# Gated graph attention layer followed by multi-head masked attention over nodes

A Trainium2 kernel in raw Bass, and a series of changes to it. Each change is traced through the code, then its result is given.

`layer0` walks eight blocks of 256 nodes, two per `Turn`, in a software pipeline in which the tensor, scalar, vector and gpsimd engines run the same step numbers, each at its own lags. The tensor engine transposes adjacency into `bank[4]` to `bank[7]` and accumulates high/low split products into `bank[0]` to `bank[3]`. The scalar engine rounds the high parts, takes Exp and copies finished banks into `pg` and `ph`, while the vector engine forms edge scores, low parts and the gated, normalised epilogue. Gpsimd forms `et_lo` and adds adjacency into the bias that the sync engine stores for `layer1`, which then runs attention head by head. Semaphore counts such as `g_done`, `mixed` and `in_small` order every hand-over between engines and DMA queues.

## The inputs

The reference program's inputs, by name, type and shape:

~~~text
x: float32 [2048, 256]
adj: float32 [2048, 2048]
L0_gnn_W_sa: float32 [256, 256]
L0_gnn_a_sa: float32 [1, 512]
L0_gnn_W_gcnb: float32 [256, 256]
L0_gnn_b_gcnb: float32 [256]
L0_gnn_Wa: float32 [1, 512]
L0_gnn_ba: float32 [1]
L0_gnn_Wb: float32 [1, 512]
L0_gnn_bb: float32 [1]
L1_gnn_Wq: float32 [256, 2048]
L1_gnn_Wk: float32 [256, 2048]
L1_gnn_Wv: float32 [256, 2048]
L1_gnn_Wout: float32 [2048, 256]
~~~

## The kernel

This version passes the check below. Parts that the changes do not touch are left out, as marked.

~~~python
import concourse.bass as bass
from concourse import mybir
from contextlib import ExitStack
P = 128
BANK = 512
BIG = float(2 ** 100)
REF_MASK = -1.0e6
LOWEST = -3.0e38
def gnn_two_layers(nc, x, adj, w_sa, a_sa, w_gcnb, b_gcnb, wa, ba, wb, bb, wq, wk, wv, wout, out):
    f32, f32r = mybir.dt.float32, mybir.dt.float32r
    ALU, ACT, AX = mybir.AluOpType, mybir.ActivationFunctionType, mybir.AxisListType
    N, D = x.shape
    HEADS = wq.shape[1] // D
    C = HEADS
    R = N // C
    KT = D // P
    RC = R // P
    NT = N // P
    QCH = N // BANK
    LN_EPS = 1e-5
    bias_d = nc.dram_tensor("bias_scratch", (NT, P, N), f32, kind="Internal").ap()
    x1_d = nc.dram_tensor("x1_scratch", (P, NT * D), f32, kind="Internal").ap()
    x1t_d = nc.dram_tensor("x1t_scratch", (P, KT, N), f32, kind="Internal").ap()
    whole = ExitStack()
    with whole:
        bank = [whole.enter_context(nc.psum_tensor(f"bank{i}", [P, BANK], f32)) for i in range(8)]
        def keep(name, shape, dt=f32):
            return whole.enter_context(nc.sbuf_tensor(name, shape, dt))
# ... lines 29 to 32 left out
def layer0(nc, g):
    f32, f32r, ALU, ACT = g["f32"], g["f32r"], g["ALU"], g["ACT"]
    N, D, C, RC, KT, NT, QCH = (g[k] for k in ("N", "D", "C", "RC", "KT", "NT", "QCH"))
    bank, ident, masked_count = g["bank"], g["ident"], g["masked_count"]
    GW = D + 2
    HW = D + 1
    RING = 4
    JP = NT // 2
    TURN = 2 * JP
    IB = RC * P
    ADDS = 4
    LEAST = -8872.0
    LINKS = 14
    ctx = ExitStack()
    with ctx:
        def sb(name, shape, dt=f32):
            return ctx.enter_context(nc.sbuf_tensor("l0_" + name, shape, dt))
        def sem(name):
            return ctx.enter_context(nc.semaphore("l0_" + name))
# ... lines 52 to 96 left out
        XT_SLOTS = KT * RC * 2
# ... lines 98 to 100 left out
        SLOTS = GATE0 + 1
        slot_bank = [bank[4 + i % 4] for i in range(SLOTS)]
        def xt_order():
            return [(kt, rc, ch) for rc in range(RC) for ch in range(2) for kt in range(KT)]
        def xt_dst(t, kt, rc, ch):
            v = t[:, kt, rc * P * C:(rc + 1) * P * C].rearrange("x (p c) -> x c p", c=C)
            return v[:, 4 * ch:4 * ch + 4, :]
        class Turn:
            def __init__(self, kind, it):
                self.kind, self.it = kind, it
            def live(self, back):
                return {"first": back >= 0, "loop": True, "drain": back < 0}[self.kind]
            def step(self, s, lag):
                return s - lag if self.live(s - lag) else None
            def block(self, s, at):
                b, m = divmod(s - at, JP)
                return b if m == 0 and self.live(b) else None
            def n(self, per_step, k):
                return self.it * (per_step * TURN) + k
            def blocks(self, per_block, k):
                return self.it * (per_block * 2) + k
        def turns(eng, body):
            body(Turn("first", 0), TURN)
            with eng.Fori(1, C // 2) as it:
                body(Turn("loop", it), TURN)
            body(Turn("drain", C // 2), JP + 3)
        def wait(eng, s, value):
            if not (isinstance(value, int) and value <= 0):
                eng.wait_ge(s, value)
        block = ctx.enter_context(nc.Block())
        @block.sync
        def _(sp):
            xv = g["x"].rearrange("(rc p c) d -> p rc c d", rc=RC, p=P)
            for i in (0, 2):
                rc, ch = divmod(i, 2)
                sp.dma_start(xn[:, rc, 4 * ch:4 * ch + 4, :], xv[:, rc, 4 * ch:4 * ch + 4, :]).then_inc(in_x[i], 16)
            sp.dma_start(proj[:, :, 0:D], g["w_gcnb"].rearrange("(k p) n -> p k n", p=P)).then_inc(in_w, 16)
            sp.dma_start(proj[:, :, GW:GW + D], g["w_sa"].rearrange("(k p) n -> p k n", p=P)).then_inc(in_w, 16)
            sp.wait_ge(in_w, 32)
            sp.wait_ge(in_small, 128)
            sp.dma_start(adj_n[0][:], adj_v[0]).then_inc(adj_in[0], 16)
            sp.dma_start(adj_n[1][:], adj_v[1]).then_inc(adj_in[1], 16)
            def store(c, tile, rc):
                sp.wait_ge(bias_added, c * (ADDS * RC) + ADDS * (rc + 1))
                sp.sem_inc(sp_tick)
                sp.dma_start(g["bias_d"][tile].rearrange("o p n -> (o p) n"),
                             bias_t[rc][:].rearrange("p c r -> p (c r)")).then_inc(bias_stored[rc], 16)
            with sp.Fori(0, C // 2 - 1) as it:
                for par in range(2):
                    for rc in range(RC):
                        store(it * 2 + par, bass.ds(it * 4 + par * RC + rc, 1), rc)
                    sp.wait_ge(t_full, it * TURN + (par + 1) * JP)
                    sp.sem_inc(sp_tick)
                    sp.dma_start(adj_n[par][:], adj_v[bass.ds(it * 2 + 2 + par, 1)].rearrange(
# ... lines 155 to 162 left out
            sp.wait_ge(stored, 32)
            for rc in range(RC):
                sp.wait_ge(bias_stored[rc], 16 * C)
        @block.gpsimd
        def _(pool):
            nc.gpsimd.memset(ident[:], 0.0).then_inc(ident_ready, 1)
            pool.wait_ge(ident_ready, 1)
            nc.gpsimd.affine_select(out=ident[:], in_=ident[:], compare_op=ALU.not_equal, fill=1.0, base=0,
                                    pattern=[[-1, P]], channel_multiplier=1).then_inc(ident_ready, 1)
            def body(turn, steps):
                for s in range(steps):
                    if (e := turn.step(s, 2)) is not None:
                        wait(pool, et_hi_ready, turn.n(1, e + 1))
                        wait(pool, h_done, turn.n(1, e + 1 - RING))
                        nc.gpsimd.tensor_tensor(et_lo[e % RING][:], edge[e % RING][:], et_hi[e % RING][:].bitcast(f32),
                                                ALU.subtract).then_inc(et_lo_ready, 1)
                    part, rc = s % ADDS, s // ADDS % RC
                    rc = 1 - rc
                    if (c := turn.block(s, ADDS * (rc + 1) + part)) is not None:
                        wait(pool, counted, turn.blocks(RC, c * RC + rc + 1))
                        cols = slice(C // ADDS * part, C // ADDS * (part + 1))
                        src = adj_n[c % 2][:, rc, :].rearrange("p (r c) -> p c r", c=C)[:, cols, :]
                        nc.gpsimd.tensor_tensor(bias_t[rc][:, cols, :], bias_t[rc][:, cols, :], src, ALU.add).then_inc(bias_added, 1)
            turns(pool, body)
        @block.tensor
        def _(pe):
            pe.wait_ge(ident_ready, 2)
            slot = 0
            def take():
                nonlocal slot
                if slot >= 4:
                    pe.wait_ge(slot_free, slot - 3)
                slot += 1
                return slot_bank[slot - 1]
            for kt, rc, ch in xt_order():
                pe.wait_ge(in_x[2 * rc + ch], 16)
                b = take()
                for i in range(4):
                    last = nc.tensor.transpose(b[:, i * P:(i + 1) * P], xn[:, rc, 4 * ch + i, kt * P:(kt + 1) * P], ident[:])
                last.then_inc(slot_full, 1)
            pe.wait_ge(slot_free, XT_SLOTS)
            pe.wait_ge(in_w, 32)
            pe.wait_ge(in_small, 128)
            pe.wait_ge(wl_ready, 4)
            for j in range(NT):
                for o, w in ((0, GW), (GW, HW)):
# ... lines 209 to 212 left out
                    last.then_inc(slot_full, 1)
            pe.wait_ge(wl_done, KT)
            for q in range(QCH):
                b = take()
# ... lines 217 to 226 left out
            last.then_inc(slot_full, 1)
            pe.wait_ge(slot_free, SLOTS)
            def products(s, acc, t_hi, t_lo, m_hi, m_lo, done):
                jp = s % JP
                for jj in range(2):
                    j = 2 * jp + jj
                    for rc in range(RC):
                        o, rows = bank[acc + rc][:, 0:GW], slice(rc * P, (rc + 1) * P)
                        first, end = jp == 0 and jj == 0, jp == JP - 1 and jj == 1
                        nc.tensor.matmul(o, t_hi[s % RING][:, jj, rows], m_hi[:, j, :], start=first, stop=False)
                        nc.tensor.matmul(o, t_hi[s % RING][:, jj, rows], m_lo[:, j, :], start=False, stop=False)
                        last = nc.tensor.matmul(o, t_lo[s % RING][:, jj, rows], m_hi[:, j, :], start=False, stop=end)
                last.then_inc(done, 1)
            def body(turn, steps):
                for s in range(steps):
                    if (t := turn.step(s, 0)) is not None:
                        par, jp = divmod(t, JP)
                        if jp == 0:
                            pe.wait_ge(adj_in[par], turn.it * 16 + 16)
                        wait(pe, e_masked, turn.n(1, t - 3))
                        for jj in range(2):
                            for rc in range(RC):
                                j = 2 * jp + jj
                                last = nc.tensor.transpose(bank[4 + t % 4][:, (jj * RC + rc) * P:(jj * RC + rc + 1) * P],
                                                           adj_n[par][:, rc, j * P:(j + 1) * P], ident[:])
                        last.then_inc(t_full, 1)
                    if (t := turn.step(s, 4)) is not None:
                        wait(pe, et_lo_ready, turn.n(1, t + 1))
                        if t % JP == 0:
                            wait(pe, ph_copied, turn.blocks(1, t // JP))
                        products(t, 2, et_hi, et_lo, h_hi, h_lo, h_done)
                    if (t := turn.step(s, 2)) is not None:
                        wait(pe, at_lo_ready, turn.n(1, t + 1))
                        if t % JP == 0:
                            wait(pe, pg_copied, turn.blocks(1, t // JP))
                        products(t, 0, at_hi, at_lo, g_hi, g_lo, g_done)
            turns(pe, body)
            pe.wait_ge(x1_ready, C)
            for n, (kt, rc, ch) in enumerate(xt_order()):
                for i in range(4):
                    last = nc.tensor.transpose(bank[n][:, i * P:(i + 1) * P], xn[:, rc, 4 * ch + i, kt * P:(kt + 1) * P], ident[:])
                last.then_inc(x1t_full, 1)
        @block.scalar
        def _(act):
            xv = g["x"].rearrange("(rc p c) d -> p rc c d", rc=RC, p=P)
            for i in (1, 3):
                rc, ch = divmod(i, 2)
                act.dma_start(xn[:, rc, 4 * ch:4 * ch + 4, :], xv[:, rc, 4 * ch:4 * ch + 4, :]).then_inc(in_x[i], 16)
            act.dma_start(a_bc, g["a_sa"].partition_broadcast(P)).then_inc(in_small, 16)
            for i, w in enumerate((g["wa"], g["wb"])):
                col = w.rearrange("o (s k p) -> p s k o", s=2, p=P)
                act.dma_start(proj[:, :, D + i:D + i + 1], col[:, 0], allow_slow_non_contiguous=True).then_inc(in_small, 16)
                act.dma_start(gate_x[:, :, i:i + 1], col[:, 1], allow_slow_non_contiguous=True).then_inc(in_small, 16)
            act.dma_start(b_bc[:], g["b_gcnb"].partition_broadcast(P)).then_inc(in_small, 16)
            for i, b in enumerate((g["ba"], g["bb"])):
                act.dma_start(gate_b[:, i:i + 1], b.partition_broadcast(P)).then_inc(in_small, 16)
            for s in range(PROJ0, LEFT0):
                j, which = divmod(s - PROJ0, 2)
                act.wait_ge(slot_full, s + 1)
                if which == 0:
                    nc.scalar.copy(g_hi[:, j, :], slot_bank[s][:, 0:GW]).then_inc(slot_hi, 1)
                else:
                    nc.scalar.copy(h_hi[:, j, 0:D], slot_bank[s][:, 0:D]).then_inc(slot_hi, 1)
            def body(turn, steps):
                def mixed_at(c, k):
                    return turn.blocks(LINKS, c * LINKS + k)
                for s in range(steps):
                    if (c := turn.block(s, 10)) is not None:
                        act.wait_ge(g_done, turn.n(1, (c + 1) * JP))
                        wait(act, mixed, mixed_at(c - 1, 8))
                        nc.scalar.copy(pg[:, 0, :], bank[0][:, 0:GW])
                        nc.scalar.copy(pg[:, 1, :], bank[1][:, 0:GW]).then_inc(pg_copied, 1)
                    if (c := turn.block(s, 12)) is not None:
                        act.wait_ge(h_done, turn.n(1, (c + 1) * JP))
                        nc.scalar.copy(ph[:, 0, :], bank[2][:, 0:GW])
                        nc.scalar.copy(ph[:, 1, :], bank[3][:, 0:GW]).then_inc(ph_copied, 1)
                    if (e := turn.step(s, 0)) is not None:
                        act.wait_ge(leaky_ready, turn.n(1, e + 1))
                        nc.scalar.activation(edge[e % RING][:], edge[e % RING][:], ACT.Exp, scale=-1.0).then_inc(exp_ready, 1)
                    if (t := turn.step(s, 0)) is not None:
                        act.wait_ge(t_full, turn.n(1, t + 1))
                        wait(act, g_done, turn.n(1, t + 1 - RING))
                        nc.scalar.copy(at_hi[t % RING][:], bank[4 + t % 4][:].rearrange("p (j i) -> p j i", j=2)).then_inc(at_hi_ready, 1)
                    if (e := turn.step(s, 2)) is not None:
                        act.wait_ge(e_masked, turn.n(1, e + 1))
                        wait(act, h_done, turn.n(1, e + 1 - RING))
                        nc.scalar.copy(et_hi[e % RING][:], edge[e % RING][:]).then_inc(et_hi_ready, 1)
                    for rc, at in ((0, 3), (1, 7)):
                        if (c := turn.block(s, at)) is not None:
                            act.wait_ge(mask_ready, turn.blocks(RC, c * RC + rc + 1))
                            tile = turn.it * (2 * RC) + c * RC + rc
                            nc.scalar.activation(count_junk[:], bias_t[rc][:].rearrange("p c r -> p (c r)"), ACT.Copy, scale=-1.0 / BIG,
                                                 accum_out=masked_count[:, bass.ds(tile, 1)]).then_inc(counted, 1)
                            act.wait_ge(counted, turn.blocks(RC, c * RC + rc + 1))
                    if (c := turn.block(s, 13)) is not None:
                        act.wait_ge(mixed, mixed_at(c, 1))
                        nc.scalar.activation(gates[:, 1], gates[:, 0], ACT.Tanh, scale=0.5).then_inc(gate_tanh, 1)
                    if (c := turn.block(s, 15)) is not None:
                        act.wait_ge(mixed, mixed_at(c, 8))
                        nc.scalar.activation(mix[:, 1], mix[:, 0], ACT.Tanh, scale=0.5).then_inc(mix_tanh, 1)
                    if (c := turn.block(s, 17)) is not None:
                        act.wait_ge(mixed, mixed_at(c, 13))
                        nc.scalar.activation(rstd[:, 1, :], rstd[:, 0, :], ACT.Sqrt).then_inc(std_ready, 1)
            turns(act, body)
            for n in range(0, XT_SLOTS, 2):
                act.wait_ge(x1t_full, n + 1)
                nc.scalar.copy(xt_dst(xt, *xt_order()[n]), bank[n][:].rearrange("x (c p) -> x c p", c=4)).then_inc(x1t_ready, 1)
        @block.vector
        def _(dve):
# ... lines 336 to 339 left out
            for s, (kt, rc, ch) in enumerate(xt_order()):
                dve.wait_ge(slot_full, s + 1)
                nc.vector.tensor_copy(xt_dst(xt, kt, rc, ch), slot_bank[s][:].rearrange("x (c p) -> x c p", c=4)).then_inc(slot_free, 1)
            dve.wait_ge(in_w, 32)
            dve.wait_ge(in_small, 128)
            for kt in range(KT):
                for o, dst in ((0, wl[:, kt, :]), (D, proj[:, kt, GW + D:GW + D + 1])):
# ... lines 347 to 351 left out
            for s in range(PROJ0, LEFT0):
                j, which = divmod(s - PROJ0, 2)
                dve.wait_ge(slot_hi, s - PROJ0 + 1)
                if which == 0:
                    nc.vector.tensor_tensor(g_lo[:, j, :], slot_bank[s][:, 0:GW], g_hi[:, j, :].bitcast(f32), ALU.subtract).then_inc(slot_free, 1)
                else:
                    nc.vector.tensor_copy(s_right[:, j:j + 1], slot_bank[s][:, D:D + 1])
# ... lines 359 to 366 left out
            nc.vector.tensor_tensor(gate_xi[:, :, :], slot_bank[SLOTS - 1][:, 0:2 * NT].rearrange("p (t o) -> p t o", o=2),
                                    gate_b[:].rearrange("p (u o) -> p u o", u=1).broadcast_to((P, NT, 2)), ALU.add).then_inc(slot_free, 1)
            dve.wait_ge(slot_free, SLOTS)
            def body(turn, steps):
                def leaky(t):
                    par, jp = divmod(t, JP)
                    r = t % RING
                    wait(dve, et_lo_ready, turn.n(1, t + 1 - RING))
                    for jj in range(2):
                        j = 2 * jp + jj
                        row = s_left[:, bass.ds(turn.it * 2 + par, 1)].rearrange("x o r p -> x (o r p)")
                        last = nc.vector.tensor_scalar(edge[r][:, jj, :], row, s_right[:, j:j + 1], LEAST, ALU.add, ALU.max)
                    last.then_inc(z_ready, 1)
                    dve.wait_ge(z_ready, turn.n(1, t + 1))
                    nc.vector.scalar_tensor_tensor(out=edge[r][:], in0=edge[r][:], scalar=0.01, in1=edge[r][:],
                                                   op0=ALU.mult, op1=ALU.max).then_inc(leaky_ready, 1)
                def transposed(t):
                    r, tr = t % RING, bank[4 + t % 4][:].rearrange("p (j i) -> p j i", j=2)
                    dve.wait_ge(at_hi_ready, turn.n(1, t + 1))
                    nc.vector.tensor_tensor(at_lo[r][:], tr, at_hi[r][:].bitcast(f32), ALU.subtract).then_inc(at_lo_ready, 1)
                    dve.wait_ge(exp_ready, turn.n(1, t + 1))
                    nc.vector.scalar_tensor_tensor(out=edge[r][:], in0=tr, scalar=0.0, in1=edge[r][:],
                                                   op0=ALU.not_equal, op1=ALU.mult).then_inc(e_masked, 1)
                def mask(c, rc):
                    dve.wait_ge(adj_in[c % 2], turn.it * 16 + 16)
                    wait(dve, bias_stored[rc], turn.blocks(16, 16 * c))
                    src = adj_n[c % 2][:, rc, :].rearrange("p (r c) -> p c r", c=C)
                    nc.vector.tensor_scalar(bias_t[rc][:], src, 0.0, -BIG, ALU.is_equal, ALU.mult).then_inc(mask_ready, 1)
                def epilogue(c, part):
                    made = {0: 0, 1: 4, 2: 8, 3: 13}[part]
                    t0 = turn.it * 4 + c * 2
                    def link(ins):
                        nonlocal made
                        made += 1
                        ins.then_inc(mixed, 1)
                        dve.wait_ge(mixed, turn.blocks(LINKS, c * LINKS + made))
                    if part == 0:
                        dve.wait_ge(pg_copied, turn.blocks(1, c + 1))
                        dve.wait_ge(ph_copied, turn.blocks(1, c + 1))
                        link(nc.vector.tensor_tensor(gates[:, 0], pg[:, :, D:D + 2], gate_xi[:, bass.ds(t0, 2), :], ALU.add))
                        link(nc.vector.tensor_tensor(mix[:, 0], pg[:, :, 0:D], b_bc[:].rearrange("p (u d) -> p u d", u=1).broadcast_to((P, RC, D)), ALU.add))
                        link(nc.vector.tensor_scalar(den[:, 0, :].rearrange("p (r o) -> p r o", o=1), ph[:, :, D:D + 1], 1e-5, None, ALU.add))
                        link(nc.vector.reciprocal(den[:, 1, :], den[:, 0, :]))
                    if part == 1:
                        dve.wait_ge(gate_tanh, turn.blocks(1, c + 1))
                        link(nc.vector.tensor_scalar(gates[:, 2], gates[:, 1], 0.5, 0.5, ALU.mult, ALU.add))
                        link(nc.vector.tensor_tensor(gates[:, 0, :, 0:1], gates[:, 2, :, 0:1], den[:, 1, :].rearrange("p (r o) -> p r o", o=1), ALU.mult))
                        for rc in range(RC):
                            last = nc.vector.tensor_scalar(ph[:, rc, 0:D], ph[:, rc, 0:D], gates[:, 0, rc, 0:1], None, ALU.mult)
                        link(last)
                        for rc in range(RC):
                            last = nc.vector.scalar_tensor_tensor(out=mix[:, 0, rc, :], in0=mix[:, 0, rc, :], scalar=gates[:, 2, rc, 1:2],
                                                                  in1=ph[:, rc, 0:D], op0=ALU.mult, op1=ALU.add)
                        link(last)
                    if part == 2:
                        dve.wait_ge(mix_tanh, turn.blocks(1, c + 1))
                        link(nc.vector.tensor_scalar(mix[:, 1], mix[:, 1], 0.5, 0.5, ALU.mult, ALU.add))
                        xc = xn[:, :, bass.ds(turn.it * 2 + c, 1), :].rearrange("p r o d -> p r (o d)")
                        link(nc.vector.tensor_tensor(mix[:, 0], mix[:, 1], xc, ALU.add))
                        dve.sem_inc(dve_tick)
                        for rc in range(RC):
                            last = nc.vector.bn_stats(stats[:, rc, :], mix[:, 0, rc, :])
                        link(last)
                        dve.sem_inc(dve_tick)
                        for rc in range(RC):
                            last = nc.vector.bn_aggr(moments[:, rc, :], stats[:, rc, :])
                        link(last)
                        link(nc.vector.tensor_scalar(rstd[:, 0, :].rearrange("p (r o) -> p r o", o=1), moments[:, :, 1:2], g["LN_EPS"], None, ALU.add))
                    if part == 3:
                        dve.wait_ge(std_ready, turn.blocks(1, c + 1))
                        link(nc.vector.reciprocal(rstd[:, 2, :], rstd[:, 1, :]))
                        for rc in range(RC):
                            row = xn[:, rc, bass.ds(turn.it * 2 + c, 1), :].rearrange("p o d -> p (o d)")
                            last = nc.vector.tensor_scalar(row, mix[:, 0, rc, :], moments[:, rc, 0:1], rstd[:, 2, rc:rc + 1],
                                                           ALU.subtract, ALU.mult)
                        last.then_inc(x1_ready, 1)
                        assert made == LINKS
                for s in range(steps):
                    if (t := turn.step(s, 0)) is not None:
                        leaky(t)
                    if (t := turn.step(s, 1)) is not None:
                        transposed(t)
                    for rc, at in ((0, 2), (1, 6)):
                        if (c := turn.block(s, at)) is not None:
                            mask(c, rc)
                    for part in range(4):
                        if (c := turn.block(s, 12 + 2 * part)) is not None:
                            epilogue(c, part)
            turns(dve, body)
            for n in range(1, XT_SLOTS, 2):
                dve.wait_ge(x1t_full, n + 1)
                nc.vector.tensor_copy(xt_dst(xt, *xt_order()[n]), bank[n][:].rearrange("x (c p) -> x c p", c=4)).then_inc(x1t_ready, 1)
def layer1(nc, g):
    f32, f32r, ALU, ACT, AX = g["f32"], g["f32r"], g["ALU"], g["ACT"], g["AX"]
    N, D, HEADS, C, R, RC, KT, NT = (g[k] for k in ("N", "D", "HEADS", "C", "R", "RC", "KT", "NT"))
    bank, ident, masked_count = g["bank"], g["ident"], g["masked_count"]
    NB = N // BANK
    TPB = BANK // P
    QCH = N // BANK
    CH = D * C // BANK
    PROBS = TPB + 1
    RING = 3
    HALF_SCALE = D ** -0.5 / 2
    PROJ = 2 * CH
    SLOTS_H = 3 * PROJ + NT * QCH + NB * TPB // 2
    SPLITS_H = 3 * CH
    ctx = ExitStack()
    with ctx:
        def sb(name, shape, dt=f32):
            return ctx.enter_context(nc.sbuf_tensor("l1_" + name, shape, dt))
        def sem(name):
            return ctx.enter_context(nc.semaphore("l1_" + name))
# ... lines 479 to 511 left out
        class Walk:
            PER_HEAD = dict(slot=SLOTS_H, proj=3 * PROJ, split=SPLITS_H, used=SPLITS_H, rows=1, head=1, tile=NT, block=NB, pt=NB * NT)
            def __init__(self):
                self.n = dict.fromkeys(self.PER_HEAD, 0)
                self.it = None
                self.out_slot = 0
            def at(self, what, k=0):
                here = self.n[what] + k
                return here if self.it is None else self.it * self.PER_HEAD[what] + here
            def past(self, what, k=1):
                self.n[what] += k
# ... lines 523 to 571 left out
        def last_part(do):
            do.lead(NB - 1)
            do.attend(NB - 1)
            do.project_out(NB - 1)
        WEIGHTS = ["k"] * CH + ["q"] * 2 + ["v"] * CH + ["q"] * 2
        CHUNK = list(range(CH)) + [0, 1] + list(range(CH)) + [2, 3]
        src_of = {"k": g["wk"], "q": g["wq"], "v": g["wv"]}
        block = ctx.enter_context(nc.Block())
        @block.gpsimd
        def _(pool):
            def load_w(i, h):
                v = src_of[WEIGHTS[i]].rearrange("(k p) n -> p k n", p=P)
                if h is None:
                    if i >= 2:
                        pool.wait_ge(w_split, i - 1)
                else:
                    pool.wait_ge(w_split, h * SPLITS_H + i - 1)
                    pool.sem_inc(pool_tick)
                pool.dma_start(w_raw[i % 2][:], v[:, :, CHUNK[i] * BANK:(CHUNK[i] + 1) * BANK]).then_inc(w_in[i % 2], 16)
            pool.dma_start(xh_raw[:], g["x1t_d"][:, :, 0:R]).then_inc(x_in, 16)
            load_w(0, None)
            load_w(1, None)
            pool.dma_start(wo_raw[:], g["wout"][0:D, :].rearrange("(k p) n -> p k n", p=P)).then_inc(wo_in, 16)
            for i in range(2, SPLITS_H):
                load_w(i, None)
            with pool.Fori(1, HEADS) as h:
                pool.wait_ge(xh_split, h)
                pool.sem_inc(pool_tick)
                pool.dma_start(xh_raw[:], g["x1t_d"][:, :, bass.ds(h * R, R)]).then_inc(x_in, 16)
                load_w(0, h)
                load_w(1, h)
                pool.wait_ge(wo_split, h)
                pool.sem_inc(pool_tick)
                pool.dma_start(wo_raw[:], g["wout"][bass.ds(h * D, D), :].rearrange("(k p) n -> p k n", p=P)).then_inc(wo_in, 16)
                for i in range(2, SPLITS_H):
                    load_w(i, h)
            pool.wait_ge(xh_split, HEADS)
            pool.dma_start(xh_raw[:], g["x1t_d"][:, :, 0:R]).then_inc(x_in, 16)
            for i in range(2):
                pool.wait_ge(w_split, HEADS * SPLITS_H + i - 1)
                pool.dma_start(w_raw[i][:], src_of["k"].rearrange("(k p) n -> p k n", p=P)[:, :, i * BANK:(i + 1) * BANK]).then_inc(w_in[i], 16)
            pool.wait_ge(x_in, 16 * (HEADS + 1))
        @block.sync
        def _(sp):
# ... lines 616 to 631 left out
        @block.tensor
        def _(pe):
            w = Walk()
            def take():
                if w.it is not None or w.n["slot"] >= 4:
                    pe.wait_ge(slot_free, w.at("slot", -3))
                b = bank[w.n["slot"] % 4]
                w.past("slot")
                return b
            def three(o, a_hi, a_lo, b_hi, b_lo, start, stop):
                nc.tensor.matmul(o, a_hi, b_hi, start=start, stop=False)
                nc.tensor.matmul(o, a_hi, b_lo, start=False, stop=False)
                return nc.tensor.matmul(o, a_lo, b_hi, start=False, stop=stop)
            class Do:
                def rows(self):
                    pass
                def split(self):
                    pass
                def out_weights(self):
                    self.wo_lag = 0
                def project(self, which, j):
                    if which == "k" and j == 0:
                        w.past("head")
                        pe.wait_ge(xh_split, w.at("head"))
                        self.wo_lag = -1
                    wh, wl = w_hi[w.n["used"] % 2], w_lo[w.n["used"] % 2]
                    w.past("used")
                    pe.wait_ge(w_split, w.at("used"))
                    for i in range(2):
                        b = take()
# ... lines 662 to 674 left out
                def scores(self, nb, t):
                    if t == 0:
                        pe.wait_ge(slot_free, w.at("slot", self.q_slot - w.n["slot"]))
                    for q in range(QCH):
                        if t == 0 and nb > 0 and q == QCH - 1:
                            self.lead(nb - 1)
                        b = take()
                        for k in range(KT):
                            rows, keys = slice(t * P, (t + 1) * P), slice(q * BANK, (q + 1) * BANK)
                            last = three(b[:], qt_hi[:, k, rows], qt_lo[:, k, rows], kt_hi[:, k, keys], kt_lo[:, k, keys], k == 0, k == KT - 1)
                        last.then_inc(slot_full, 1)
                def transposes(self, nb, k):
                    if w.it is not None or w.n["pt"] >= 2:
                        pe.wait_ge(pt_split, w.at("pt", -1))
                    for t in range(TPB):
                        last = nc.tensor.transpose(bank[4 + k % 2][:, t * P:(t + 1) * P],
                                                   probs[:, (nb * TPB + t) % PROBS, k * P:(k + 1) * P], ident[:])
                    last.then_inc(pt_full, 1)
                    w.past("pt")
                def lead(self, nb):
                    w.past("block")
                    pe.wait_ge(probs_ready, w.at("block") * TPB)
                    self.transposes(nb, 0)
                    self.transposes(nb, 1)
                def attend(self, nb):
                    for k in range(NT):
                        if k + 2 < NT:
                            self.transposes(nb, k + 2)
                        behind = min(k + 3, NT)
                        pe.wait_ge(pt_split, w.at("pt", k + 1 - behind))
                        if k == 0 and (w.it is not None or w.n["block"] > 1):
                            pe.wait_ge(ot_split, w.at("block", -1))
                        ph, pl = pt_hi[(nb * NT + k) % RING], pt_lo[(nb * NT + k) % RING]
                        for d in range(KT):
# ... lines 709 to 711 left out
                def project_out(self, nb):
                    pe.wait_ge(ot_split, w.at("block"))
                    pe.wait_ge(wo_split, w.at("head", self.wo_lag))
                    for pair in range(TPB // 2):
                        b = take()
                        for i in range(2):
                            t = 2 * pair + i
                            for k in range(KT):
                                rows = slice(t * P, (t + 1) * P)
                                last = three(b[:, i * D:(i + 1) * D], ot_hi[:, k, rows], ot_lo[:, k, rows], wo_hi[:, k, :], wo_lo[:, k, :],
                                             k == 0, k == KT - 1)
                        last.then_inc(slot_full, 1)
# ... lines 724 to 726 left out
        def _(act):
            w = Walk()
            class Do:
                def split(self):
                    i = w.n["split"]
                    w.past("split")
                    loads = 16 * (i // 2 + 1)
                    act.wait_ge(w_in[i % 2], loads if w.it is None else w.it * (8 * SPLITS_H) + loads)
                    if w.it is not None or w.n["slot"]:
                        act.wait_ge(slot_full, w.at("slot"))
                    nc.scalar.copy(w_hi[i % 2][:], w_raw[i % 2][:]).then_inc(w_hi_ready, 1)
                    self.exponentials_left()
                def rows(self):
                    w.past("rows")
                    act.wait_ge(x_in, 16 * w.at("rows"))
                    if w.it is not None or w.n["slot"]:
                        act.wait_ge(slot_full, w.at("slot"))
                    nc.scalar.copy(xh_hi[:], xh_raw[:]).then_inc(xh_hi_ready, 1)
                def out_weights(self):
                    w.past("head")
                    act.wait_ge(wo_in, 16 * w.at("head"))
                    if w.it is not None:
                        act.wait_ge(slot_full, w.at("slot"))
                    nc.scalar.copy(wo_hi[:], wo_raw[:]).then_inc(wo_hi_ready, 1)
                def project(self, which, j):
                    for i in range(2):
# ... lines 753 to 756 left out
                        if which == "k":
                            nc.scalar.copy(kt_hi[:, i, j * BANK:(j + 1) * BANK], b[:]).then_inc(slot_hi, 1)
                        elif which == "q":
                            nc.scalar.mul(qt_hi[:, i, :], b[:], HALF_SCALE).then_inc(slot_hi, 1)
                        else:
                            dst = v_hi[:, 4 * j:4 * j + 4, :].rearrange("p (c r) d -> p r c d", r=RC)[:, i]
                            nc.scalar.copy(dst, b[:].rearrange("p (c d) -> p c d", c=2)).then_inc(slot_hi, 1)
                pending = None
                late = None
                def exponentials_left(self):
                    if self.late:
                        self.exponentials(*self.late)
                        self.late = None
                def scores(self, nb, t):
                    w.past("slot", QCH)
                    w.past("tile")
                    if t == 0 and nb > 0:
                        self.lead(nb - 1)
                        self.pending = (nb, t, w.at("tile"))
                    elif t == TPB - 1:
                        self.late = (nb, t, w.at("tile"))
                    else:
                        self.exponentials(nb, t, w.at("tile"))
                def exponentials(self, nb, t, tile):
                    n = nb * TPB + t
                    p = probs[:, n % PROBS, :]
                    act.wait_ge(scores_ready, tile)
                    nc.scalar.activation(p, p, ACT.Exp, bias=exp_bias[:, n:n + 1], scale=2.0, accum_out=den[:, n:n + 1]).then_inc(probs_ready, 1)
                def transposed(self, nb, k):
                    w.past("pt")
                    act.wait_ge(pt_full, w.at("pt"))
                    if w.it is not None or w.n["pt"] > RING:
                        act.wait_ge(pt_used, w.at("pt", -RING))
                    nc.scalar.copy(pt_hi[(nb * NT + k) % RING][:], bank[4 + k % 2][:]).then_inc(pt_hi_ready, 1)
                def lead(self, nb):
                    w.past("block")
                    self.transposed(nb, 0)
                    self.transposed(nb, 1)
# ... lines 795 to 808 left out
                def project_out(self, nb):
                    self.exponentials_left()
                    w.past("slot", TPB // 2)
                    w.out_slot = w.n["slot"]
# ... lines 813 to 821 left out
                def lo(self, dst, src, hi):
                    return nc.vector.tensor_tensor(dst, src, hi.bitcast(f32), ALU.subtract)
                def split(self):
                    i = w.n["split"]
                    w.past("split")
                    dve.wait_ge(w_hi_ready, w.at("split"))
                    self.lo(w_lo[i % 2][:], w_raw[i % 2][:], w_hi[i % 2][:]).then_inc(w_split, 1)
                def rows(self):
                    w.past("rows")
                    dve.wait_ge(xh_hi_ready, w.at("rows"))
                    self.lo(xh_lo[:], xh_raw[:], xh_hi[:]).then_inc(xh_split, 1)
                def out_weights(self):
                    w.past("head")
                    dve.wait_ge(wo_hi_ready, w.at("head"))
                    self.lo(wo_lo[:], wo_raw[:], wo_hi[:]).then_inc(wo_split, 1)
                    if w.it is None:
                        nc.vector.memset(y[:], 0.0)
# ... lines 839 to 851 left out
                            def part(t):
                                return t[:, 4 * j:4 * j + 4, :].rearrange("p (c r) d -> p r c d", r=RC)[:, i]
# ... lines 854 to 879 left out
                def bias_loads(self, n):
                    k = 16 * ((w.n["tile"] - 1) // NT) * (NT // 2) + 16 * (n // 2 + 1)
                    return k if w.it is None else w.it * (8 * NT) + k
                def transposed(self, nb, k):
                    w.past("pt")
                    r = (nb * NT + k) % RING
                    dve.wait_ge(pt_hi_ready, w.at("pt"))
                    self.lo(pt_lo[r][:], bank[4 + k % 2][:], pt_hi[r][:]).then_inc(pt_split, 1)
                def lead(self, nb):
                    w.past("block")
                    self.transposed(nb, 0)
                    self.transposed(nb, 1)
# ... lines 892 to 905 left out
                def project_out(self, nb):
                    dve.wait_ge(den_step, w.at("block") * 3)
                    for pair in range(TPB // 2):
                        b = bank[w.n["slot"] % 4]
                        w.past("slot")
                        dve.wait_ge(slot_full, w.at("slot"))
                        for i in range(2):
                            n = nb * TPB + 2 * pair + i
                            last = nc.vector.scalar_tensor_tensor(out=y[:, n, :], in0=b[:, i * D:(i + 1) * D], scalar=rden[:, n:n + 1],
                                                                  in1=y[:, n, :], op0=ALU.mult, op1=ALU.add)
                        last.then_inc(slot_free, 1)
# ... lines 917 to 948 left out
_INS = ["x", "adj", "L0_gnn_W_sa", "L0_gnn_a_sa", "L0_gnn_W_gcnb", "L0_gnn_b_gcnb", "L0_gnn_Wa", "L0_gnn_ba",
        "L0_gnn_Wb", "L0_gnn_bb", "L1_gnn_Wq", "L1_gnn_Wk", "L1_gnn_Wv", "L1_gnn_Wout"]
def kernel(**inputs):
# ... lines 952 to 957 left out
    for name in _INS:
        a = _np.ascontiguousarray(inputs[name])
        arrays[f"in_{name}_dram"] = a
        args.append(nc.dram_tensor(f"in_{name}_dram", a.shape, _mybir.dt.from_np(a.dtype), kind="ExternalInput").ap())
    args.append(nc.dram_tensor("out_0_dram", (2048, 256), _mybir.dt.float32, kind="ExternalOutput").ap())
# ... lines 963 to 966 left out
~~~

## The check

Each version is built for the chip and then run in the instruction-level simulator with its race detector on. The run must end, and the outputs must be finite and agree with the reference within bounds. A version can fail by a data race (a PSUM bank conflict among them), a semaphore race, a deadlock, NaN or inf, wrong values, a read of memory that it has not written, or a refusal by the build. The simulator fills memory that was never written with NaN and refuses most reads of bytes that still belong to an earlier tile.

## Change 1, to the kernel above

~~~diff
--- before.py
+++ after.py
@@ -318,6 +318,15 @@
                             nc.scalar.activation(count_junk[:], bias_t[rc][:].rearrange("p c r -> p (c r)"), ACT.Copy, scale=-1.0 / BIG,
                                                  accum_out=masked_count[:, bass.ds(tile, 1)]).then_inc(counted, 1)
                             act.wait_ge(counted, turn.blocks(RC, c * RC + rc + 1))
+                    if (c := turn.block(s, 9)) is not None:
+                        act.wait_ge(g_done, turn.n(1, (c + 1) * JP))
+                        wait(act, mixed, mixed_at(c - 1, 8))
+                        nc.scalar.copy(pg[:, 0, :], bank[0][:, 0:GW])
+                        nc.scalar.copy(pg[:, 1, :], bank[1][:, 0:GW]).then_inc(pg_copied, 1)
+                    if (c := turn.block(s, 11)) is not None:
+                        act.wait_ge(h_done, turn.n(1, (c + 1) * JP))
+                        nc.scalar.copy(ph[:, 0, :], bank[2][:, 0:GW])
+                        nc.scalar.copy(ph[:, 1, :], bank[3][:, 0:GW]).then_inc(ph_copied, 1)
                     if (c := turn.block(s, 13)) is not None:
                         act.wait_ge(mixed, mixed_at(c, 1))
                         nc.scalar.activation(gates[:, 1], gates[:, 0], ACT.Tanh, scale=0.5).then_inc(gate_tanh, 1)
@@ -393,7 +402,7 @@
                     src = adj_n[c % 2][:, rc, :].rearrange("p (r c) -> p c r", c=C)
                     nc.vector.tensor_scalar(bias_t[rc][:], src, 0.0, -BIG, ALU.is_equal, ALU.mult).then_inc(mask_ready, 1)
                 def epilogue(c, part):
-                    made = {0: 0, 1: 4, 2: 8, 3: 13}[part]
+                    made = {0: 0, 1: 4, 2: 8, 3: 10, 4: 13}[part]
                     t0 = turn.it * 4 + c * 2
                     def link(ins):
                         nonlocal made
@@ -423,7 +432,7 @@
                         link(nc.vector.tensor_scalar(mix[:, 1], mix[:, 1], 0.5, 0.5, ALU.mult, ALU.add))
                         xc = xn[:, :, bass.ds(turn.it * 2 + c, 1), :].rearrange("p r o d -> p r (o d)")
                         link(nc.vector.tensor_tensor(mix[:, 0], mix[:, 1], xc, ALU.add))
-                        dve.sem_inc(dve_tick)
+                    if part == 3:
                         for rc in range(RC):
                             last = nc.vector.bn_stats(stats[:, rc, :], mix[:, 0, rc, :])
                         link(last)
@@ -432,7 +441,7 @@
                             last = nc.vector.bn_aggr(moments[:, rc, :], stats[:, rc, :])
                         link(last)
                         link(nc.vector.tensor_scalar(rstd[:, 0, :].rearrange("p (r o) -> p r o", o=1), moments[:, :, 1:2], g["LN_EPS"], None, ALU.add))
-                    if part == 3:
+                    if part == 4:
                         dve.wait_ge(std_ready, turn.blocks(1, c + 1))
                         link(nc.vector.reciprocal(rstd[:, 2, :], rstd[:, 1, :]))
                         for rc in range(RC):
@@ -449,8 +458,8 @@
                     for rc, at in ((0, 2), (1, 6)):
                         if (c := turn.block(s, at)) is not None:
                             mask(c, rc)
-                    for part in range(4):
-                        if (c := turn.block(s, 12 + 2 * part)) is not None:
+                    for part, at in enumerate((12, 13, 15, 16, 18)):
+                        if (c := turn.block(s, at)) is not None:
                             epilogue(c, part)
             turns(dve, body)
             for n in range(1, XT_SLOTS, 2):
~~~

The change adds scalar-engine copies of `pg` and `ph` at offsets 9 and 11 beside those at 10 and 12, and splits `epilogue` into five parts at 12, 13, 15, 16 and 18, with one `dve_tick` increment removed. Two things are to be checked: whether the `made` values keep `mixed` in step with its waits, and whether `pg_copied` and `ph_copied` release `bank[0]` to `bank[3]` only after every read.

Part 0 makes links 1 to 4, part 1 makes 5 to 8, part 2 makes 9 and 10, part 3 makes 11 to 13 and part 4 makes 14. The starts 0, 4, 8, 10 and 13 therefore fit `LINKS`. `link` waits after each write, so the removed `dve_tick` takes no order away, and `mixed` stays in step.

In the first turn the scalar engine copies `bank[0]` into `pg[:, 0, :]` at `s` = 9 for block 0, and the lines at offset 10 do it again for the same block. The second copy waits for `g_done` at 8; its `mixed` value is -14 + 8 = -6, which `wait` skips. `g_done` reaches 8 through matmuls fed by scalar copies up to step 7, so nothing awaited covers the copy of step 9. Two writes of `pg` stand unordered.

`pg_copied` also counts twice per block. At `t` = 8 `products` passes its wait for 1 and can rewrite `bank[0]` under the second copy's read, which would harm a chip. The `pg` overlap is met first, because that rewrite needs the count to cross engines.

Verdict: it fails with a data race.

Result: the version failed with a data race.

~~~text
RaceCondition: Single-core race (core 0)
WRITE(l0_pg) without proper synchronization with prior op WRITE(l0_pg) which is Activation instruction #73, but this WRITE is only synchronized with Activation instructions through #66.
Prior Instruction I-1803 : ACT TensorCopy wait:S[l0_g_done]>=8 out=[dt.float32@l0_pg_set:[[516, 128], [1, 258]]] in=[dt.float32@bank0_set:[[512, 128], [1, 258]]] 
Current Instruction I-1806 : ACT TensorCopy wait:S[l0_g_done]>=8 out=[dt.float32@l0_pg_set:[[516, 128], [1, 258]]] in=[dt.float32@bank0_set:[[512, 128], [1, 258]]] 
~~~

## Change 2, to the kernel above

~~~diff
--- before.py
+++ after.py
@@ -321,7 +321,7 @@
                     if (c := turn.block(s, 13)) is not None:
                         act.wait_ge(mixed, mixed_at(c, 1))
                         nc.scalar.activation(gates[:, 1], gates[:, 0], ACT.Tanh, scale=0.5).then_inc(gate_tanh, 1)
-                    if (c := turn.block(s, 15)) is not None:
+                    if (c := turn.block(s, 14)) is not None:
                         act.wait_ge(mixed, mixed_at(c, 8))
                         nc.scalar.activation(mix[:, 1], mix[:, 0], ACT.Tanh, scale=0.5).then_inc(mix_tanh, 1)
                     if (c := turn.block(s, 17)) is not None:
@@ -393,7 +393,7 @@
                     src = adj_n[c % 2][:, rc, :].rearrange("p (r c) -> p c r", c=C)
                     nc.vector.tensor_scalar(bias_t[rc][:], src, 0.0, -BIG, ALU.is_equal, ALU.mult).then_inc(mask_ready, 1)
                 def epilogue(c, part):
-                    made = {0: 0, 1: 4, 2: 8, 3: 13}[part]
+                    made = {0: 0, 1: 4, 2: 8, 3: 10, 4: 13}[part]
                     t0 = turn.it * 4 + c * 2
                     def link(ins):
                         nonlocal made
@@ -423,7 +423,7 @@
                         link(nc.vector.tensor_scalar(mix[:, 1], mix[:, 1], 0.5, 0.5, ALU.mult, ALU.add))
                         xc = xn[:, :, bass.ds(turn.it * 2 + c, 1), :].rearrange("p r o d -> p r (o d)")
                         link(nc.vector.tensor_tensor(mix[:, 0], mix[:, 1], xc, ALU.add))
-                        dve.sem_inc(dve_tick)
+                    if part == 3:
                         for rc in range(RC):
                             last = nc.vector.bn_stats(stats[:, rc, :], mix[:, 0, rc, :])
                         link(last)
@@ -432,7 +432,7 @@
                             last = nc.vector.bn_aggr(moments[:, rc, :], stats[:, rc, :])
                         link(last)
                         link(nc.vector.tensor_scalar(rstd[:, 0, :].rearrange("p (r o) -> p r o", o=1), moments[:, :, 1:2], g["LN_EPS"], None, ALU.add))
-                    if part == 3:
+                    if part == 4:
                         dve.wait_ge(std_ready, turn.blocks(1, c + 1))
                         link(nc.vector.reciprocal(rstd[:, 2, :], rstd[:, 1, :]))
                         for rc in range(RC):
@@ -449,8 +449,8 @@
                     for rc, at in ((0, 2), (1, 6)):
                         if (c := turn.block(s, at)) is not None:
                             mask(c, rc)
-                    for part in range(4):
-                        if (c := turn.block(s, 12 + 2 * part)) is not None:
+                    for part, at in enumerate((12, 13, 15, 16, 18)):
+                        if (c := turn.block(s, at)) is not None:
                             epilogue(c, part)
             turns(dve, body)
             for n in range(1, XT_SLOTS, 2):
~~~

The change moves the scalar engine's Tanh on `mix` from offset 15 to 14 and splits `epilogue` into five parts at 12, 13, 15, 16 and 18, with one `dve_tick` increment removed. Two things are to be checked: whether the `mixed` count awaited at offset 14 is reached without a circular wait, and whether the five `made` values give `LINKS` ordered increments per block, the drain included.

The scalar wait at offset 14 asks for `mixed_at(c, 8)`, and link 8 is the last of part 1, which the vector engine issues at 13. Part 1 awaits `gate_tanh` from the scalar engine's offset 13, and that Tanh awaits link 1 from part 0 at 12. The scalar Exp of step 13 needs `leaky(13)`, which stands ahead of `epilogue` in vector step 13. That vector step needs `at_hi_ready` and `exp_ready` of step 12 and `et_lo_ready` of step 9. Every edge leads to an earlier offset or line, so no circle closes.

The parts make 4, 4, 2, 3 and 1 links, matching starts 0, 4, 8, 10 and 13 and ending at 14. `bn_stats` follows link 10, for which `link` itself waits, so the lost tick removes no order. Part 4 sits at 18 and the next block's part 0 at 20, so blocks never interleave. In the drain's `JP + 3` = 11 steps block 7 runs its parts at 4, 5, 7, 8 and 10, with Tanh at 6 and Sqrt at 9. Eight blocks give 112 increments.

Verdict: it passes the check.

Result: the version passed the check.

## Change 3, to the kernel above

~~~diff
--- before.py
+++ after.py
@@ -136,8 +136,6 @@
                 sp.dma_start(xn[:, rc, 4 * ch:4 * ch + 4, :], xv[:, rc, 4 * ch:4 * ch + 4, :]).then_inc(in_x[i], 16)
             sp.dma_start(proj[:, :, 0:D], g["w_gcnb"].rearrange("(k p) n -> p k n", p=P)).then_inc(in_w, 16)
             sp.dma_start(proj[:, :, GW:GW + D], g["w_sa"].rearrange("(k p) n -> p k n", p=P)).then_inc(in_w, 16)
-            sp.wait_ge(in_w, 32)
-            sp.wait_ge(in_small, 128)
             sp.dma_start(adj_n[0][:], adj_v[0]).then_inc(adj_in[0], 16)
             sp.dma_start(adj_n[1][:], adj_v[1]).then_inc(adj_in[1], 16)
             def store(c, tile, rc):
@@ -169,12 +167,20 @@
             pool.wait_ge(ident_ready, 1)
             nc.gpsimd.affine_select(out=ident[:], in_=ident[:], compare_op=ALU.not_equal, fill=1.0, base=0,
                                     pattern=[[-1, P]], channel_multiplier=1).then_inc(ident_ready, 1)
+            pool.dma_start(a_bc, g["a_sa"].partition_broadcast(P)).then_inc(in_small, 16)
+            for i, w in enumerate((g["wa"], g["wb"])):
+                col = w.rearrange("o (s k p) -> p s k o", s=2, p=P)
+                pool.dma_start(proj[:, :, D + i:D + i + 1], col[:, 0], allow_slow_non_contiguous=True).then_inc(in_small, 16)
+                pool.dma_start(gate_x[:, :, i:i + 1], col[:, 1], allow_slow_non_contiguous=True).then_inc(in_small, 16)
+            pool.dma_start(b_bc[:], g["b_gcnb"].partition_broadcast(P)).then_inc(in_small, 16)
+            for i, b in enumerate((g["ba"], g["bb"])):
+                pool.dma_start(gate_b[:, i:i + 1], b.partition_broadcast(P)).then_inc(in_small, 16)
             def body(turn, steps):
                 for s in range(steps):
-                    if (e := turn.step(s, 2)) is not None:
+                    if (e := turn.step(s, 1)) is not None:
                         wait(pool, et_hi_ready, turn.n(1, e + 1))
                         wait(pool, h_done, turn.n(1, e + 1 - RING))
-                        nc.gpsimd.tensor_tensor(et_lo[e % RING][:], edge[e % RING][:], et_hi[e % RING][:].bitcast(f32),
+                        nc.gpsimd.tensor_tensor(et_lo[e % RING][:], edge[e % 2][:], et_hi[e % RING][:].bitcast(f32),
                                                 ALU.subtract).then_inc(et_lo_ready, 1)
                     part, rc = s % ADDS, s // ADDS % RC
                     rc = 1 - rc
~~~

The change drops two sync-engine waits before the `adj_n` loads, issues the small loads from the gpsimd queue as well, and computes `et_lo` one step earlier from `edge[e % 2]`. Two things are to be checked: whether `in_small` at 128 shows that every small load has landed with no unordered writes, and whether `edge[e % 2]` holds step `e`'s masked values when `et_lo` is computed.

The scalar engine still issues its eight small loads, 8 × 16 = 128 on `in_small`, and gpsimd now issues the same eight, making 256. Both lists begin with `a_bc`. Neither engine waits on `in_small` before its load, and the two writes of `a_bc` travel on different queues. The Trainium skill's DMA page says such queues share 16 engines and interleave, and that only an awaited completion semaphore orders two transfers. The writes of `a_bc` race.

The duplicated bytes are equal, yet a chip can be harmed too: the waits for 128 can be met by four loads from each queue, which leaves both `gate_b` columns unaccounted for.

`et_hi[e % RING]` is copied from `edge[e % RING]` with `RING` = 4, and gpsimd subtracts it from `edge[e % 2]`. At `e` = 2 it reads `edge[0]`, which belongs to step 0 or 4, so `et_lo` is wrong. This second fault comes later, since `et_lo` follows gpsimd's own `a_bc` load and needs `et_hi` from the scalar loop, which follows the projection copies and the scalar engine's `a_bc` load.

Verdict: it fails with a data race.

Result: the version failed with a data race.

~~~text
RaceCondition: Single-core race (core 0)
WRITE(l0_bias_t1) without proper synchronization with prior op WRITE(l0_bias_t1) that updates l0_in_small to 16, but this WRITE only waited on l0_in_small >= 0. Both are SDMA packets (numbered per (queue, engine) ring, over the whole run, in the order their producers registered them): prior is packets on SWDGE queue 0 (qPoolDynamic) engines 0,1,2,3,4,5,6,7,8,9,10,11,12,13,14,15 (#0 on engine 0); current is packets on HWDGE queue of Activation (qActDynamicHW) engines 0,1,2,3,4,5,6,7,8,9,10,11,12,13,14,15 (#2 on engine 0): different DMA queues, and nothing but a waited semaphore orders packets a [cut]
[cut]
~~~
